# A change to a kernel

A Trainium2 kernel in raw Bass. Each change is traced through the code before it is run; then its result is given, and at the end why.

## The inputs

The reference program's inputs, by name, type and shape:

~~~text
x: float32 [12500, 16]
src: int32 [400000]
dst: int32 [400000]
edge_attr_8: float32 [400000, 8]
node_vec1: float32 [12500, 1]
L0_gnn_W1: float32 [16, 96]
L0_gnn_a_src1: float32 [3, 32]
L0_gnn_a_dst1: float32 [3, 32]
L0_gnn_b1: float32 [96]
L0_gnn_W2: float32 [96, 32]
L0_gnn_a_src2: float32 [1, 32]
L0_gnn_a_dst2: float32 [1, 32]
L0_gnn_b2: float32 [32]
L0_gnn_Wf: float32 [32, 16]
L0_gnn_bf: float32 [16]
L1_gnn_W1: float32 [16, 32]
L1_gnn_b1: float32 [32]
L1_gnn_gamma: float32 [32]
L1_gnn_beta: float32 [32]
L1_gnn_W2: float32 [32, 16]
L1_gnn_b2: float32 [16]
L2_gnn_W1: float32 [64, 32]
L2_gnn_b1: float32 [64]
L2_gnn_W2: float32 [16, 64]
L2_gnn_b2: float32 [16]
L3_gnn_W_msg_tp: float32 [16, 8, 16]
L3_gnn_W_msg_lin: float32 [16, 16]
L3_gnn_W_upd_tp: float32 [16, 16, 16]
L3_gnn_W_upd_lin: float32 [16, 16]
~~~

## The kernel

This version passes the check below. Parts that the changes do not touch are left out, as marked.

~~~python
import numpy as np
import concourse.bass as bass
from concourse import mybir
from contextlib import ExitStack
F32 = mybir.dt.float32
BF16 = mybir.dt.bfloat16
F16 = mybir.dt.float16
I32 = mybir.dt.int32
ALU = mybir.AluOpType
ACT = mybir.ActivationFunctionType
AX = mybir.AxisListType
P = 128
N, E = 12500, 400000
LANE = E // P
CH = 125
NCH = LANE // CH
PAIRS = NCH // 2
GRP = 5
NG = CH // GRP
DG = 4
DC = DG * GRP
SG = NG - DG
SC = SG * GRP
LS = NCH * SC
NT = 100
NP = NT * P
# ... lines 27 to 30 left out
PC = 40
PARTS, PART_T = 2, mybir.dt.float32r
NB = PC // BE
PCH = CH - PC
# ... lines 35 to 44 left out
        self.eng, self.sem, self.n, self.base, self.starts = eng, sem, 0, [], []
# ... lines 46 to 60 left out
def over_chunks(eng, body, chain=None, per=0):
    with eng.Fori(0, PAIRS) as j:
        if chain:
            chain.enter(j, 2 * per)
        body(2 * j, 0, j)
        body(2 * j + 1, 1, j)
        if chain:
            chain.leave(PAIRS, 2 * per)
    body(NCH - 1, 0, PAIRS)
# ... lines 70 to 75 left out
class Ctx:
    def __init__(self, nc, stack):
        self.nc, self.stack, self.count = nc, stack, 0
# ... lines 79 to 82 left out
    def sem(self, name):
        sem = self.stack.enter_context(self.nc.semaphore(name))
        self.stack.callback(self.nc.sync.sem_clear, sem)
        return sem
    def pool_dma_sem(self, name):
        sem = self.stack.enter_context(self.nc.semaphore(name))
# ... lines 89 to 91 left out
    def dram(self, name, shape, dt=F32):
        return self.nc.dram_tensor(name, shape, dt).ap()
def scope(k):
    return Ctx(k.nc, k.stack.enter_context(ExitStack()))
def node_linear(k, name, src, w, out, K, M):
    groups = NT // GRP
    with ExitStack() as st:
        c = Ctx(k.nc, st)
        stage = [c.sb(f"{name}_stage{b}", [P, GRP, K]) for b in range(2)]
# ... lines 101 to 103 left out
        staged, transposed, copied, product, evacuated = (
# ... lines 105 to 126 left out
            def _(a):
                def copy(n, b):
                    a.wait_ge(transposed, n + 1)
                    a.activation(tT[b][:, :], pT[b][:, 0:GRP * P], ACT.Copy).then_inc(copied, 1)
                with a.Fori(0, groups // 2) as j:
                    copy(2 * j, 0)
                    copy(2 * j + 1, 1)
# ... lines 134 to 172 left out
            def _(v):
                ch = Chain(v, step)
                ch(v.tensor_reduce(mean[:, :], x[:, :, :], axis=AX.X, op=ALU.add))
                ch(v.tensor_scalar(mean[:, :], mean[:, :], 1.0 / D, None, ALU.mult))
                ch(v.tensor_tensor(x[:, :, :], x[:, :, :], bc(mean[:, :], [P, NT, D], 2), ALU.subtract))
                ch(v.tensor_tensor(sq[:, :, :], x[:, :, :], x[:, :, :], ALU.mult))
                ch(v.tensor_reduce(var[:, :], sq[:, :, :], axis=AX.X, op=ALU.add))
                v.tensor_scalar(var[:, :], var[:, :], 1.0 / D, 1e-5, ALU.mult, ALU.add).then_inc(var_ready, 1)
                v.wait_ge(sd_ready, 1)
                ch(v.reciprocal(var[:, :], sd[:, :]))
                ch(v.tensor_tensor(out[:, :, :], x[:, :, :], bc(var[:, :], [P, NT, D], 2), ALU.mult))
            @block.scalar
            def _(a):
                a.wait_ge(var_ready, 1)
                a.activation(sd[:, :], var[:, :], ACT.Sqrt).then_inc(sd_ready, 1)
# ... lines 188 to 194 left out
            def _(v):
                ch = Chain(v, step)
                ch(v.tensor_tensor(x[:, :, :], x[:, :, :], bc(bias, shape, 1), ALU.add))
                v.tensor_scalar(tmp[:, :, :], x[:, :, :], 0.0, None, ALU.min).then_inc(neg, 1)
                ch(v.tensor_scalar(x[:, :, :], x[:, :, :], 0.0, SELU_SCALE, ALU.max, ALU.mult))
                v.wait_ge(exps, 1)
                ch(v.tensor_scalar(tmp[:, :, :], tmp[:, :, :], 1.0, SELU_ALPHA * SELU_SCALE,
                                   ALU.subtract, ALU.mult))
                ch(v.tensor_tensor(x[:, :, :], x[:, :, :], tmp[:, :, :], ALU.add))
            @block.scalar
            def _(a):
                a.wait_ge(neg, 1)
                a.activation(tmp[:, :, :], tmp[:, :, :], ACT.Exp).then_inc(exps, 1)
def store_nodes(k, name, parts, table):
    with ExitStack() as st:
        c = Ctx(k.nc, st)
        stored = c.sem(name + "_stored")
        with k.nc.Block() as block:
            @block.sync
            def _(s):
                at = 0
                view = table[0:NP, :].rearrange("(t p) f -> p t f", p=P)
                for part in parts:
                    w = part.shape[2]
                    s.dma_start(view[:, :, at:at + w], part).then_inc(stored, 16)
                    at += w
                s.wait_ge(stored, 16 * len(parts))
# ... lines 222 to 226 left out
            def _(v):
                body(v, Chain(v, step))
def lane_carries(k, name, last, F, order, op, scans):
    with ExitStack() as st:
# ... lines 231 to 237 left out
        got, sent = c.pool_dma_sem(name + "_got"), c.pool_dma_sem(name + "_sent")
        buf, table = k.lanes[0:P, 0:F], k.carried[0:P + 1, 0:F]
        scanned = 2 if op == ALU.add else 3
        with k.nc.Block() as block:
# ... lines 242 to 255 left out
            def _(g):
                g.indirect_dma_start(out=ends[:, :], out_offset=None, in_=scans[0:E, :],
                                     in_offset=bass.IndirectOffsetOnAxis(ap=order["mend_from"][:, 0:1], axis=0)
                                     ).then_inc(got, 16)
                g.wait_ge(step, scanned + 1)
                g.indirect_dma_start(out=scans, in_=ends[:, :], in_offset=None,
                                     out_offset=bass.IndirectOffsetOnAxis(ap=order["mend_to"][:, 0:1], axis=0)
                                     ).then_inc(sent, 16)
                g.wait_ge(sent, 16)
            @block.sync
            def _(s):
                with k.nc.allow_non_contiguous_dma("transpose of a small tile"):
                    s.dma_start(buf, last).then_inc(out_sem, 16)
                    s.wait_ge(out_sem, 16)
                    s.dma_start(T[:, :], buf.rearrange("p f -> f p")).then_inc(in_sem, 16)
                    s.dma_start(whole[:, :], order["whole_row"].to_broadcast([F, P])).then_inc(in_sem, 16)
                    s.wait_ge(step, scanned)
                    s.dma_start(table[0:P, :].rearrange("p f -> f p"), T[:, :]).then_inc(shifted, 16)
                    s.wait_ge(shifted, 16)
                    s.dma_start(carried[1:P, :], table[0:P - 1, :]).then_inc(back, 16)
def mend_tables(k, name, order, first_id):
    tab = k.dram(name + "_tab", [NP, 3])
    with ExitStack() as st:
# ... lines 279 to 281 left out
        to = c.sb(name + "_to", [P, 1])
# ... lines 283 to 289 left out
        got, step = c.pool_dma_sem(name + "_got"), c.sem(name + "_step")
        with k.nc.Block() as block:
            @block.gpsimd
            def _(g):
                g.indirect_dma_start(out=row[:, :], out_offset=None, in_=tab,
                                     in_offset=bass.IndirectOffsetOnAxis(ap=first_id[:, 0:1], axis=0)
                                     ).then_inc(got, 16)
            @block.vector
            def _(v):
                ch = Chain(v, step)
                v.wait_ge(got, 16)
                ch(v.tensor_copy(order["mend_from"][:, :], row[:, 0:1]))
                ch(v.tensor_tensor(row[:, 1:2], row[:, 1:2], k.part[:, :], ALU.is_equal))
                ch(v.tensor_tensor(row[:, 1:2], row[:, 1:2], row[:, 2:3], ALU.mult))
                ch(v.tensor_scalar(spare[:, :], k.part[:, :], float(E), None, ALU.add))
                ch(v.tensor_tensor(to[:, :], row[:, 0:1], spare[:, :], ALU.subtract))
                ch(v.tensor_tensor(to[:, :], to[:, :], row[:, 1:2], ALU.mult))
                ch(v.tensor_tensor(to[:, :], to[:, :], spare[:, :], ALU.add))
                ch(v.tensor_copy(order["mend_to"][:, :], to[:, :]))
def extract(k, name, scans, order, out, F, op):
    with ExitStack() as st:
# ... lines 311 to 313 left out
        staged, joined = ([c.sem(f"{name}_{s}{b}") for b in range(2)] for s in ("staged", "joined"))
        got = [c.pool_dma_sem(f"{name}_got{b}") for b in range(2)]
        shape = [P, XT, F]
        with k.nc.Block() as block:
            @block.gpsimd
            def _(g):
                def step(i, b, j):
                    g.wait_ge(joined[b], j + 1)
                    g.tensor_copy(si[b][:, :], order["end"][:, cols(i, XT)]).then_inc(staged[b], 1)
                    g.wait_ge(staged[b], j + 1)
                    g.nop(nofuse=True)
                    for t in range(XT):
                        g.indirect_dma_start(out=gs[b][:, t, :], out_offset=None, in_=scans[0:E, :],
                                             in_offset=bass.IndirectOffsetOnAxis(ap=si[b][:, t:t + 1], axis=0)
                                             ).then_inc(got[b], 16)
# ... lines 329 to 332 left out
            def _(v):
                for b in range(2):
                    v.sem_inc(joined[b], 1)
                def step(i, b, j):
                    v.wait_ge(got[b], (j + 1) * (16 * XT))
# ... lines 338 to 346 left out
def spread(k, name, values, F, table, first):
    view = table_view(k, F, E + NP)
    with ExitStack() as st:
# ... lines 350 to 352 left out
        staged = c.sem(name + "_staged")
        sent, got = c.pool_dma_sem(name + "_sent"), c.pool_dma_sem(name + "_got")
        with k.nc.Block() as block:
            @block.gpsimd
            def _(g):
                with g.Fori(0, NT // XT) as i:
                    g.tensor_copy(si[:, :], k.by_dst["begin"][:, cols(i, XT)]).then_inc(staged, 1)
                    g.tensor_copy(sv[:, :, :], values[:, cols(i, XT), :]).then_inc(staged, 1)
                    g.wait_ge(staged, 2 * i + 2)
                    g.nop(nofuse=True)
                    for t in range(XT):
                        g.indirect_dma_start(out=view, in_=sv[:, t, :], in_offset=None,
                                             out_offset=bass.IndirectOffsetOnAxis(ap=si[:, t:t + 1], axis=0)
                                             ).then_inc(sent, 16)
                    g.wait_ge(sent, (i + 1) * (16 * XT))
                    g.nop(nofuse=True)
                g.indirect_dma_start(out=first, out_offset=None, in_=table,
                                     in_offset=bass.IndirectOffsetOnAxis(ap=k.first_dst[:, 0:1], axis=0)
                                     ).then_inc(got, 16)
# ... lines 372 to 381 stand in the diff
            g.sem_inc(begun, 1)
# ... lines 383 to 410 stand in the diff
        t = Ctx(k.nc, st)
        iota_i = t.sb("iota_i", [P, P], I32)
        part_i = t.sb("part_i", [P, 1], I32)
        part_one = t.sb("part_one", [P, P])
        lane_first = t.sb("lane_first", [P, 1], I32)
        loaded, made, step, whole_out = (t.sem(s) for s in ("su_loaded", "su_made", "su_step", "su_whole"))
        xclear = t.sem("su_xclear")
        with k.nc.Block() as block:
            @block.sync
            def _(s):
                s.dma_start(c.dst_i[:, :], dst.rearrange("(p c) -> p c", p=P)).then_inc(loaded, 16)
                s.dma_start(c.src_i[:, :], src.rearrange("(p c) -> p c", p=P)).then_inc(loaded, 16)
                s.wait_ge(xclear, 2)
                with k.nc.allow_non_contiguous_dma("one value of each lane"):
                    s.dma_start(lane_first[1:P, :],
                                dst.rearrange("(p c) -> p c", p=P)[0:P - 1, LANE - 1:LANE]).then_inc(loaded, 16)
# ... lines 427 to 435 left out
            def _(g):
                g.iota(iota_i[:, :], pattern=[[1, P]], base=0, channel_multiplier=0).then_inc(step, 1)
                g.iota(part_i[:, :], pattern=[[0, 1]], base=0, channel_multiplier=1).then_inc(step, 1)
            @block.vector
            def _(v):
# ... lines 441 to 460 left out
                v.tensor_reduce(c.whole[:, :], c.keep_d[:, :], axis=AX.X, op=ALU.min).then_inc(made, 1)
# ... lines 462 to 494 left out
            def _(pe):
                pe.matmul(pt[:, 0:NT], k.before[:, :], counts[:, :], start=True, stop=True)
                pe.matmul(pt[:, NT:2 * NT], k.ones[:, :], counts[:, :], start=True, stop=True).then_inc(summed, 1)
            @block.gpsimd
            def _(g):
                g.iota(idx[:, :], pattern=[[P, NT]], base=E, channel_multiplier=1).then_inc(iotad, 1)
# ... lines 501 to 545 left out
def scan_chunk(v, ch, data, keep, carry, F, op=ALU.mult, op1=ALU.add, at=0):
# ... lines 547 to 553 left out
    return steps, max(n for _, n, _ in steps)
def histograms(k, c, name):
# ... lines 556 to 562 left out
    cleared, ready, used, counted, zero_made, zeroed = (
# ... lines 564 to 575 left out
    def vector(v, ch, i, q, b, landed):
        start, n, _ = steps[q]
        v.wait_ge(used, i * len(steps) + q + 1)
        for first in range(0, n, GRP):
# ... lines 580 to 583 left out
            for o, (lo, hi) in enumerate(digits_of):
                v.tensor_tensor(oh_lo[o][b][:, part, :], bc(lo[:, at], [P, m, P], 2),
                                bc(k.iota[:, :], [P, m, P], 1), ALU.is_equal).then_inc(ready, 1)
                v.tensor_tensor(oh_hi[o][b][:, part, :], bc(hi[:, at], [P, m, NT], 2),
                                bc(k.iota[:, 0:NT], [P, m, NT], 1), ALU.is_equal).then_inc(ready, 1)
    def vector_last(v):
        v.wait_ge(used, NCH * len(steps) + 2)
# ... lines 591 to 598 left out
    def tensor(pe, i, q, b):
        start, n, direct = steps[q]
        pe.wait_ge(ready, i * made[-1] + made[q])
# ... lines 602 to 629 left out
def gat_gather(k, name, table, F, heads, edges, maxes, carry, side):
    FX = F - heads
    with ExitStack() as st:
        c = Ctx(k.nc, st)
        G = [c.sb(f"{name}_G{b}", [P, CH, F]) for b in range(2)]
        S = [c.sb(f"{name}_S{b}", [P, CH, heads]) for b in range(2)]
        stage = [c.sb(f"{name}_stage{b}", [P, CH], I32) for b in range(2)]
        neg = c.sb(name + "_neg", [P, CH])
        side = side(k, c, name + "h")
        staged = [c.sem(f"{name}_staged{b}") for b in range(2)]
        got = [c.pool_dma_sem(f"{name}_got{b}") for b in range(2)]
        stored = [c.sem(f"{name}_stored{b}") for b in range(2)]
        scanned, step = c.sem(name + "_scanned"), c.sem(name + "_step")
        begun = c.sem(name + "_begun")
# ... lines 644 to 659 stand in the diff
                ch(v.memset(carry[:, 0:heads], -BIG))
                side.vector_first(v)
                def chunk(i, b, j):
                    side.vector_chunk(v, ch, i, b, lambda n: v.wait_ge(begun, i * NG + n // GRP + 1))
                    v.wait_ge(stored[b], (j + 1) * 32)
                    ch(v.tensor_scalar(neg[:, :], k.keep_d[:, cols(i)], 1.0, BIG, ALU.subtract, ALU.mult))
                    v.wait_ge(got[b], (j + 1) * (16 * CH))
                    for h in range(heads):
                        ch.loose(v.tensor_tensor_scan(S[b][:, :, h], neg[:, :], G[b][:, :, FX + h],
# ... lines 669 to 672 left out
                over_chunks(v, chunk, ch, 1 + heads + side.chained)
                side.vector_last(v)
            @block.tensor
            def _(pe):
                side.tensor_first(pe)
                over_chunks(pe, lambda i, b, j: side.tensor_chunk(pe, i, b))
            @block.scalar
            def _(a):
                side.scalar(a)
            @block.sync
# ... lines 683 to 694 stand in the diff
    FX = F - heads
    FO = heads * FX + heads
    with ExitStack() as st:
        c = Ctx(k.nc, st)
        G = [c.sb(f"{name}_G{b}", [P, CH, F]) for b in range(2)]
# ... lines 700 to 704 left out
        stored = [c.sem(f"{name}_stored{b}") for b in range(2)]
        scanned, step, logits, probs = (c.sem(name + s) for s in ("_scanned", "_step", "_logits", "_probs"))
        with k.nc.Block() as block:
            @block.sync
            def _(s):
                for b in range(2):
                    s.sem_inc(stored[b], 16)
                def load(i, b):
                    s.dma_start(G[b][:, :, :],
# ... lines 714 to 716 left out
                def chunk(i, b, j, more):
                    s.wait_ge(scanned, i + 1)
                    s.dma_start(rows(scans)[:, cols(i), :], W[b][:, :, :]).then_inc(stored[b], 16)
                    if more:
                        load(i + 2, b)
# ... lines 722 to 732 left out
            def _(v):
# ... lines 734 to 759 left out
                over_chunks(v, chunk, ch, 5 + 3 * heads + FO)
            @block.scalar
            def _(a):
                def chunk(i, b, j):
                    a.wait_ge(logits, i + 1)
                    a.activation(W[b][:, :, heads * FX:FO], W[b][:, :, heads * FX:FO], ACT.Exp).then_inc(probs, 1)
                over_chunks(a, chunk)
def gcn_gather(k, name, table, values, left, scans, carry, side):
    with ExitStack() as st:
        c = Ctx(k.nc, st)
        G = [c.sb(f"{name}_G{b}", [P, CH, D]) for b in range(2)]
        stage = [c.sb(f"{name}_stage{b}", [P, PCH], I32) for b in range(2)]
        staged = [c.sem(f"{name}_staged{b}") for b in range(2)]
        got = [c.pool_dma_sem(f"{name}_got{b}") for b in range(2)]
        stored = [c.sem(f"{name}_stored{b}") for b in range(2)]
        scanned, step = c.sem(name + "_scanned"), c.sem(name + "_step")
        side = side(k, c, name + "h")
        match = Match(k, c, name + "m", left)
        with k.nc.Block() as block:
# ... lines 779 to 785 stand in the diff
                ch(v.memset(carry[:, 0:D], 0.0))
                match.vector_first(v, ch, values)
                side.vector_first(v)
                def chunk(i, b, j):
                    match.heat(v, i, 0)
                    v.wait_ge(stored[b], (j + 1) * 16)
                    for m in range(max(NB + 1, side.groups)):
# ... lines 793 to 798 left out
                        if 1 <= m <= NB:
                            match.empty(v, G[b], i, m - 1)
                    v.wait_ge(match.emptied, (i + 1) * NB + 2)
                    v.wait_ge(got[b], (j + 1) * (16 * PCH))
                    for f in range(D):
                        ch.loose(v.tensor_tensor_scan(G[b][:, :, f], k.keep_d[:, cols(i)], G[b][:, :, f],
                                                      carry[:, f:f + 1], ALU.mult, ALU.add))
                    ch.wait()
                    v.tensor_copy(carry[:, 0:D], G[b][:, CH - 1, :]).then_inc(scanned, 1)
# ... lines 808 to 811 left out
            def _(pe):
                match.tensor_first(pe)
                side.tensor_first(pe)
                def chunk(i, b, j):
                    for m in range(max(NB + 1, side.groups)):
                        if m < side.groups:
                            side.tensor_rows(pe, i, side.ranges[0][0] + m)
                        if m < NB:
                            match.multiply(pe, i, m)
                        if 1 <= m <= NB:
                            match.collapse(pe, i, m - 1)
                        if m < side.groups:
                            side.tensor(pe, i, side.ranges[0][0] + m, False)
                over_chunks(pe, chunk)
            @block.scalar
            def _(a):
                side.scalar(a)
            @block.sync
# ... lines 830 to 847 stand in the diff
    per = 3
    steps = -(-SG // per)
    pB = [c.ps(f"{name}_pB{b}", [P, 2048]) for b in range(2)]
    junk = [c.sb(f"{name}_junk{g}", [P, (g + 1) * P]) for g in range(GRP)]
# ... lines 852 to 855 left out
    def vector(v, ch, i, q, b, landed):
        n = len(groups(q)) * GRP
        ch(v.tensor_copy(src_f[:, 0:n], k.src_i[:, bass.ds(i * CH + DC + q * per * GRP, n)]))
# ... lines 859 to 869 left out
        v.sem_inc(used, 1)
# ... lines 871 to 879 left out
    return LongSteps(vector, tensor, steps, steps + SG * (GRP + 1), tensor_first=lambda pe: pe.sem_inc(used, 2))
def count_before_group(k, c, name, q0, groups, table_in):
# ... lines 882 to 884 left out
    table = k.free_place
# ... lines 886 to 892 left out
    def vector(v, ch, i, q):
# ... lines 894 to 907 left out
        v.tensor_tensor(k.rank[:, at], r5[:, :], k.rank[:, at], ALU.add).then_inc(ranked, 1)
# ... lines 909 to 912 left out
    def tensor_rows(pe, i, q):
        for g in range(GRP):
            at = bass.ds(i * CH + q * GRP + g, 1)
# ... lines 916 to 918 left out
    def tensor(pe, i, q, direct):
# ... lines 920 to 922 left out
        for g in range(GRP):
            mm = pe.matmul(pR[:, g * NT:(g + 1) * NT], loT[:, g, :], table[:, :], start=True, stop=True)
# ... lines 925 to 928 left out
        mm.then_inc(added, 1)
    def scalar(a):
        with a.Fori(0, NCH * groups + 1) as n:
            a.wait_ge(added, n + 1)
# ... lines 933 to 941 stand in the diff
            g.nop(nofuse=True)
# ... lines 943 to 948 stand in the diff
        src_f = c.sb(name + "_src_f", [P, NCH, PC])
        turned = c.ps(name + "_turned", [PC, NCH * P])
        node = c.sb(name + "_node", [PC, NCH * P], I32)
        part = c.sb(name + "_part", [PC, NCH * P], I32)
        both = c.sb(name + "_both", [PC, 2, NCH * P], F16)
        staged, transposed, step, stored = (c.sem(name + s) for s in ("_staged", "_transposed", "_step", "_stored"))
        with k.nc.Block() as block:
            @block.tensor
            def _(pe):
                pe.wait_ge(staged, 1)
                for i in range(NCH):
                    mm = pe.transpose(turned[:, i * P:(i + 1) * P], src_f[:, i, :], k.ident[:, :])
                mm.then_inc(transposed, 1)
            @block.vector
            def _(v):
                ch = Chain(v, step)
                v.tensor_copy(src_f[:, :, :], k.src_i[:, :].rearrange("p (i c) -> p i c", c=CH)[:, :, PCH:CH]
                              ).then_inc(staged, 1)
                v.wait_ge(transposed, 1)
                ch(v.tensor_copy(node[:, :], turned[:, :]))
                ch(v.tensor_scalar(part[:, :], node[:, :], 7, MR - 1, ALU.logical_shift_right, ALU.bitwise_and))
                ch(v.tensor_copy(both[:, 1, :], part[:, :]))
                ch(v.tensor_scalar(part[:, :], node[:, :], 10, 7, ALU.logical_shift_right, ALU.logical_shift_left))
                ch(v.tensor_scalar(node[:, :], node[:, :], P - 1, None, ALU.bitwise_and))
                ch(v.tensor_tensor(both[:, 0, :], node[:, :], part[:, :], ALU.add))
            @block.sync
            def _(s):
                s.wait_ge(step, 6)
                for h in range(2):
                    s.dma_start(k.match[h].rearrange("i (c l) -> c i l", l=P),
                                both[:, h, :].rearrange("c (i l) -> c i l", l=P)).then_inc(stored, 16)
                s.wait_ge(stored, 32)
class Match:
# ... lines 982 to 988 left out
        self.first = c.sb(name + "_first", [P, MJ])
# ... lines 990 to 997 left out
    def vector_first(self, v, ch, values):
# ... lines 999 to 1012 left out
        v.sem_inc(self.masked, 2)
        v.sem_inc(self.emptied, 2)
    def tensor_first(self, pe):
        pe.sem_inc(self.multiplied, 2)
        pe.sem_inc(self.folded, 2)
        pe.wait_ge(self.split, 1)
    def load(self, s, i, m):
        at = slice(m * BE * P, (m + 1) * BE * P)
        for h in range(2):
            s.dma_start(self.row[:, h, at],
                        self.k.match[h][bass.ds(i, 1), at].to_broadcast([P, BE * P])).then_inc(self.rows_in[m], 16)
# ... lines 1024 to 1065 left out
class DirectSums:
# ... lines 1067 to 1090 left out
    def vector(self, v, k, M, i, d, b):
# ... lines 1092 to 1099 left out
        v.tensor_tensor(self.wide[b][:, :, :], bc(self.oh_hi[b][:, :], [P, NT, D], 2),
                        M[:, bass.ds(d, 1), 0:D].to_broadcast([P, NT, D]), ALU.mult).then_inc(self.made, 1)
    def tensor(self, pe, i, d, b):
        pe.wait_ge(self.made, (i * DC + d) * 2 + 2)
        self.products(pe, b, False)
    def vector_last(self, v, out):
        v.wait_ge(self.added, NCH * DC + 2)
# ... lines 1107 to 1109 left out
def release_messages(g, b, j, sent, mfree):
    g.wait_ge(sent[b], (j + 1) * (16 * SC))
    g.nop(nofuse=True).then_inc(mfree[b], 1)
def sheaf_edges(k, name, table, scans, messages, first, carry, w1, b1, w2, b2, direct, wide):
    F = D + 1
    with ExitStack() as st:
        c = Ctx(k.nc, st)
        G = [c.sb(f"{name}_G{b}", [P, CH, F]) for b in range(2)]
        X = [c.sb(f"{name}_X{b}", [P, CH, F]) for b in range(2)]
        M = [c.sb(f"{name}_M{b}", [P, CH, F]) for b in range(2)]
        O = c.sb(name + "_O", [P, CH, D])
        stage = [c.sb(f"{name}_stage{b}", [P, CH], I32) for b in range(2)]
        rstage = [c.sb(f"{name}_rstage{b}", [P, SC], I32) for b in range(2)]
# ... lines 1123 to 1135 left out
        staged = [c.sem(f"{name}_staged{b}") for b in range(2)]
        rstaged = [c.sem(f"{name}_rstaged{b}") for b in range(2)]
        got = [c.pool_dma_sem(f"{name}_got{b}") for b in range(2)]
        free = [c.sem(f"{name}_free{b}") for b in range(2)]
        sent = [c.pool_dma_sem(f"{name}_sent{b}") for b in range(2)]
        mfree = [c.sem(f"{name}_mfree{b}") for b in range(2)]
        loaded = [c.sem(f"{name}_loaded{b}") for b in range(2)]
        stored = c.sem(name + "_stored")
        messaged, scanned, step, paired, transposed, copied, hidden, relued, vectored, evacuated = (
            c.sem(name + s) for s in ("_messaged", "_scanned", "_step", "_paired", "_transposed", "_copied",
                                      "_hidden", "_relued", "_vectored", "_evacuated"))
        HALF = GRP * P // 2
# ... lines 1148 to 1161 stand in the diff
                    gather(2 * j + 2, 0, j + 1)
                    release_messages(g, 0, j, sent, mfree)
                    scatter(2 * j + 1, 1, j)
# ... lines 1165 to 1171 stand in the diff
                scatter(NCH - 1, 0, PAIRS)
                g.wait_ge(sent[0], 16 * SC * (PAIRS + 1))
            @block.vector
            def _(v):
                for b in range(2):
                    v.sem_inc(free[b], 1)
# ... lines 1178 to 1183 left out
                def reflect(out, y, n):
                    tmp = T[:, :, 1, :]
                    ch(v.tensor_tensor(tmp, y, V[:, :, n, :], ALU.mult))
                    ch(v.tensor_reduce(dot[:, :], tmp, axis=AX.X, op=ALU.add))
                    ch(v.tensor_tensor(dot[:, :], dot[:, :], dots[:, :, n], ALU.mult))
                    take_off(out, y, n, dot[:, :])
                def chunk(i, b, j, direct_before):
# ... lines 1191 to 1195 left out
                    v.wait_ge(got[b], (j + 1) * (16 * CH))
# ... lines 1197 to 1200 left out
                    def evacuate(q):
                        v.wait_ge(vectored, i * NG + q + 1)
# ... lines 1203 to 1214 left out
                    def group_step(q, half=None):
                        v.wait_ge(transposed, i * NG + q + 1)
                        pair_group(q + 1)
                        v.wait_ge(evacuated, i * NG + q)
# ... lines 1219 to 1223 left out
                    v.wait_ge(transposed, i * NG + 1)
# ... lines 1225 to 1237 left out
                    v.wait_ge(evacuated, i * NG + (NG - 1))
                    group_dots(NG - 2)
                    evacuate(NG - 1)
                    v.wait_ge(evacuated, (i + 1) * NG)
# ... lines 1242 to 1247 left out
                    if direct_before:
                        v.wait_ge(sums.made, i * (2 * DC))
                    A = T[:, :, 0, :]
                    v.wait_ge(mfree[b], j + 1)
# ... lines 1252 to 1280 left out
            def _(pe):
                def chunk(i, direct_before):
# ... lines 1283 to 1301 left out
                    def group_step(q, d=None, half=0):
# ... lines 1303 to 1306 left out
                        pe.wait_ge(copied, i * NG + q + 2)
# ... lines 1308 to 1316 left out
                    pe.wait_ge(evacuated, i * NG + (NG - 1))
# ... lines 1318 to 1323 left out
                with pe.Fori(0, DC // 2) as m:
                    sums.tensor(pe, NCH - 1, 2 * m, 0)
                    sums.tensor(pe, NCH - 1, 2 * m + 1, 1)
            @block.scalar
            def _(a):
# ... lines 1329 to 1335 left out
                def chunk(i, b, j):
                    copy(i * NG)
                    with a.Fori(0, NG - 1) as q:
                        relu(i * NG + q)
                        copy(i * NG + q + 1)
                    relu(i * NG + (NG - 1))
                over_chunks(a, chunk)
            @block.sync
# ... lines 1344 to 1363 stand in the diff
        c = Ctx(k.nc, st)
        G = [c.sb(f"{name}_G{b}", [P, SC, F]) for b in range(2)]
        O = [c.sb(f"{name}_O{b}", [P, SC, D]) for b in range(2)]
        prev = c.sb(name + "_prev", [P, 1])
        loaded = [c.sem(f"{name}_loaded{b}") for b in range(2)]
        stored = [c.sem(f"{name}_stored{b}") for b in range(2)]
# ... lines 1370 to 1372 left out
        with k.nc.Block() as block:
            @block.sync
            def _(s):
                for b in range(2):
                    s.sem_inc(stored[b], 16)
                if find_keep:
                    s.wait_ge(cleared, 1)
                    with k.nc.allow_non_contiguous_dma("one value of each lane"):
                        s.dma_start(prev[1:P, :], rows(messages, LS)[0:P - 1, LS - 1, D:D + 1]).then_inc(prevd, 16)
                def load(i, b):
                    s.dma_start(G[b][:, :, :], rows(messages, LS)[:, cols(i, SC), :]).then_inc(loaded[b], 16)
                def chunk(i, b, j, more):
                    s.wait_ge(scanned, i + 1)
                    s.dma_start(rows(scans, LS)[:, cols(i, SC), :], O[b][:, :, :]).then_inc(stored[b], 16)
                    if more:
                        load(i + 2, b)
# ... lines 1389 to 1403 left out
            def _(v):
# ... lines 1405 to 1409 left out
                def chunk(i, b, j):
# ... lines 1411 to 1422 left out
                    v.tensor_copy(carry[:, 0:D], O[b][:, SC - 1, :]).then_inc(scanned, 1)
                    v.wait_ge(scanned, i + 1)
                over_chunks(v, chunk, ch, D + extra)
                if find_keep:
                    v.tensor_reduce(k.whole[:, :], k.keep_s[:, :], axis=AX.X, op=ALU.min).then_inc(whole, 1)
def product_edges(k, name, attr, messages, first, w, direct, wide):
    with ExitStack() as st:
# ... lines 1430 to 1432 left out
        M = [c.sb(f"{name}_M{b}", [P, CH, D]) for b in range(2)]
        rstage = [c.sb(f"{name}_rstage{b}", [P, SC], I32) for b in range(2)]
# ... lines 1435 to 1440 left out
        rstaged = [c.sem(f"{name}_rstaged{b}") for b in range(2)]
        sent = [c.pool_dma_sem(f"{name}_sent{b}") for b in range(2)]
        mfree = [c.sem(f"{name}_mfree{b}") for b in range(2)]
        loaded = [c.sem(f"{name}_loaded{b}") for b in range(2)]
        dfree, used, step, outered, transposed, copied, product, silued = (
            c.sem(name + s) for s in ("_dfree", "_used", "_step", "_outered", "_transposed", "_copied",
                                      "_product", "_silued"))
        norm = 1.0 / float(np.float32(np.sqrt(D * DE)))
        with k.nc.Block() as block:
            @block.gpsimd
            def _(g):
# ... lines 1452 to 1458 stand in the diff
                    scatter(2 * j + 1, 1, j)
                    release_messages(g, 1, j, sent, mfree)
                scatter(NCH - 1, 0, PAIRS)
                g.wait_ge(sent[0], 16 * SC * (PAIRS + 1))
            @block.vector
            def _(v):
                ch = Chain(v, step)
                ch(v.memset(begin[:, :], 0.0))
                def chunk(i, b, j):
# ... lines 1468 to 1472 left out
                    def outer_products(q):
                        at = bass.ds(q * GRP, GRP)
                        v.wait_ge(transposed, i * NG + q + 1)
# ... lines 1476 to 1480 left out
                    v.wait_ge(silued, i * NG + DG)
# ... lines 1482 to 1487 left out
                    v.wait_ge(sums.made, (i + 1) * (2 * DC))
                    v.wait_ge(outered, (i + 1) * NG)
                    v.sem_inc(dfree, 1)
                    v.sem_inc(used, 1)
                v.sem_inc(dfree, 2)
# ... lines 1493 to 1496 left out
            def _(pe):
                pe.sem_inc(transposed, 1)
# ... lines 1499 to 1510 left out
                def chunk(i, b, j):
                    with pe.Fori(0, DG + 1) as q:
                        transpose(i * NG + q)
                        multiply(i * NG + q)
                    with pe.Fori(0, DC // 2) as m:
                        for half in range(2):
                            n = i * NG + 2 * m + (DG + 1 + half)
                            transpose(n)
                            sums.tensor(pe, i, 2 * m + half, half)
                            multiply(n)
                sums.tensor_first(pe)
                over_chunks(pe, chunk)
            @block.scalar
            def _(a):
                def chunk(i, b, j):
                    a.wait_ge(mfree[b], j + 1)
                    a.wait_ge(dfree, i + 1)
                    a.nop(nofuse=True)
                    with a.Fori(0, NG) as q:
                        n = i * NG + q
# ... lines 1531 to 1533 left out
                        a.activation(M[b][:, bass.ds(q * GRP, GRP), :],
                                     pM[:, 0:GRP * D].rearrange("p (g d) -> p g d", g=GRP), ACT.Silu,
                                     scale=norm).then_inc(silued, 1)
                over_chunks(a, chunk)
            @block.sync
            def _(s):
# ... lines 1540 to 1554 stand in the diff
        k.src_i = k.sb("src_i", [P, LANE], I32)
        k.keep_d = k.sb("keep_d", [P, LANE])
        k.ident = k.sb("ident", [P, P])
        k.iota = k.sb("iota", [P, P])
        k.part = k.sb("part", [P, 1])
        k.before = k.sb("before", [P, P])
# ... lines 1561 to 1566 left out
        k.first_dst = k.sb("first_dst", [P, 1], I32)
# ... lines 1568 to 1571 left out
        first = k.sb("first", [P, SPREAD_F])
        k.by_dst = new_order(k, "by_dst")
        k.by_src = new_order(k, "by_src")
        k.lanes = k.dram("lanes", [P, 51])
        k.spread_buf = k.dram("spread_buf", [SPREAD_SIZE])
        scan16 = k.dram("scan16", [E + P, D])
        k.match = [k.dram(f"match{h}", [NCH, PC * P], F16) for h in range(2)]
        k.carried = k.dram("carried", [P + 1, 51])
        tab16 = k.dram("tab16", [NP, D])
        tab16b = k.dram("tab16b", [NP, D])
# ... lines 1582 to 1587 stand in the diff
            c = Ctx(nc, s12)
            with ExitStack() as s0:
                k.dst_i = Ctx(nc, s0).sb("dst_i", [P, LANE], I32)
                setup(k, x, src, dst)
                digits(k, "ds", k.src_i, k.src_lo, k.src_hi)
            match_rows(k, "mr")
            with ExitStack() as s2:
                k.h2 = Ctx(nc, s2).sb("h2", [P, NT, C2 + 2])
                gat1(k, w, dst, carry, first, y)
# ... lines 1597 to 1602 stand in the diff
        with nc.Block() as block:
            @block.sync
            def _(s):
                s.dma_start(out[0:FULL * P, :].rearrange("(t p) f -> p t f", p=P),
                            k.x[:, 0:FULL, :]).then_inc(stored, 16)
                s.dma_start(out[FULL * P:N, :], k.x[0:REST, FULL, :]).then_inc(stored, 16)
                s.wait_ge(stored, 32)
def load_small(k, name, copies):
    with ExitStack() as st:
        loaded = Ctx(k.nc, st).sem(name + "_loaded")
        with k.nc.Block() as block:
            @block.sync
            def _(s):
                with k.nc.allow_non_contiguous_dma("small weights"):
                    for dst, src in copies:
                        s.dma_start(dst, src).then_inc(loaded, 16)
                s.wait_ge(loaded, 16 * len(copies))
def row_bc(ap, n=P):
    return ap.rearrange("(a f) -> a f", a=1).to_broadcast([n, ap.shape[0]])
def gat1(k, w, dst, carry, first, y):
    nc = k.nc
    F = D + H1
# ... lines 1625 to 1708 left out
            def _(a):
                a.wait_ge(logits, 1)
                a.activation(pself[:, :, :], pself[:, :, :], ACT.Exp).then_inc(probs, 1)
# ... lines 1712 to 1727 left out
def gat2(k, w, carry, first, y):
    nc = k.nc
    F = C2 + 1
# ... lines 1731 to 1762 left out
def root_inverse(k, name, src, out, floor):
    with ExitStack() as st:
        c = Ctx(k.nc, st)
        t = c.sb(name + "_t", [P, NT])
        ready, rooted, done = c.sem(name + "_ready"), c.sem(name + "_rooted"), c.sem(name + "_done")
        with k.nc.Block() as block:
            @block.vector
            def _(v):
                v.tensor_scalar(t[:, :], src, floor, None, ALU.max).then_inc(ready, 1)
                v.wait_ge(rooted, 1)
                v.reciprocal(out, t[:, :]).then_inc(done, 1)
            @block.scalar
            def _(a):
                a.wait_ge(ready, 1)
                a.activation(t[:, :], t[:, :], ACT.Sqrt).then_inc(rooted, 1)
# ... lines 1778 to 1821 left out
def batch_norm_relu(k, name, h, b1, gamma, beta, HG):
    with ExitStack() as st:
# ... lines 1824 to 1829 left out
        step, ready, summed, rooted = (c.sem(name + s) for s in ("_step", "_ready", "_summed", "_rooted"))
# ... lines 1831 to 1833 left out
            def _(pe):
                for n in range(2):
                    pe.wait_ge(ready, n + 1)
                    pe.matmul(pS[:, n * HG:(n + 1) * HG], k.ones[:, :], part[:, :],
                              start=True, stop=True).then_inc(summed, 1)
            @block.scalar
            def _(a):
                a.wait_ge(ready, 3)
                a.activation(var[:, :], var[:, :], ACT.Sqrt).then_inc(rooted, 1)
# ... lines 1843 to 1889 left out
            ch(v.tensor_tensor(xd[:, :, D], k.by_dst["count"][:, :], k.by_src["count"][:, :], ALU.add))
# ... lines 1891 to 1917 left out
def product(k, w, carry, first, y, scan16, messages, attr):
# ... lines 1919 to 1922 left out
    with ExitStack() as st:
# ... lines 1924 to 1956 left out
        with ExitStack() as s3:
            c3 = Ctx(nc, s3)
            summed, silued = c3.sem("pa_summed"), c3.sem("pa_silued")
            with nc.Block() as block:
                @block.vector
                def _(v):
                    v.tensor_tensor(u[:, :, :], u[:, :, :], y[:, :, :], ALU.add).then_inc(summed, 1)
                @block.scalar
                def _(a):
                    a.wait_ge(summed, 1)
                    a.activation(u[:, :, :], u[:, :, :], ACT.Silu, scale=norm_upd).then_inc(silued, 1)
# ... lines 1968 to 1994 left out
~~~

## The check

Each version is built for the chip and then run in the instruction-level simulator with its race detector on. The run must end, and the outputs must be finite and agree with the reference within bounds. A version can fail by a data race, a semaphore race, a deadlock, NaN or inf, wrong values, a read of memory that it has not written, or a refusal by the build. The simulator fills memory that was never written with NaN and refuses most reads of bytes that still belong to an earlier tile.

## Change 1, to the kernel above

~~~diff
--- before.py
+++ after.py
@@ -372,10 +372,9 @@
                 g.wait_ge(got, 16)
 def table_view(k, F, n):
     return k.spread_buf[0:n * F].rearrange("(r f) -> r f", f=F)
-def gather_column_loop(g, k, i, j, b, table, G, stage, staged, freed, credit, got, index, count=CH, begun=None):
+def gather_column_loop(g, i, j, b, table, G, stage, staged, freed, credit, got, count=CH, begun=None):
     g.wait_ge(freed[b], (j + 1) * credit)
-    g.tensor_copy(stage[b][:, 0:count], index[:, bass.ds(i * CH, count)]).then_inc(staged[b], 1)
-    g.wait_ge(staged[b], j + 1)
+    g.wait_ge(staged[b], (j + 1) * 16)
     g.nop(nofuse=True)
     for t in range(count):
         if begun and t % GRP == 0:
@@ -383,28 +382,8 @@
         g.indirect_dma_start(out=G[b][:, t, :], out_offset=None, in_=table,
                              in_offset=bass.IndirectOffsetOnAxis(ap=stage[b][:, t:t + 1], axis=0)
                              ).then_inc(got[b], 16)
-AHEAD = 5
-def stage_first(g, stage, staged, index, count=CH):
-    g.tensor_copy(stage[0][:, 0:count], index[:, 0:count]).then_inc(staged[0], count - AHEAD)
-def gather_and_stage(g, i, j, b, table, G, stage, staged, freed, credit, got, index, count=CH, begun=None, first=False,
-                     last=False):
-    g.wait_ge(freed[b], (j + 1) * credit)
-    g.wait_ge(staged[b], (j + 1) * (count - AHEAD))
-    g.nop(nofuse=True)
-    for t in range(count):
-        if t == AHEAD and not first and not last:
-            g.wait_ge(got[1 - b], (j + b) * (16 * count))
-            g.nop(nofuse=True)
-        if t >= AHEAD and not last:
-            n = count - AHEAD
-            start, stop = (t - AHEAD) * count // n, (t - AHEAD + 1) * count // n
-            g.tensor_copy(stage[1 - b][:, start:stop], index[:, bass.ds((i + 1) * CH + start, stop - start)]
-                          ).then_inc(staged[1 - b], 1)
-        if begun and t % GRP == 0:
-            g.sem_inc(begun, 1)
-        g.indirect_dma_start(out=G[b][:, t, :], out_offset=None, in_=table,
-                             in_offset=bass.IndirectOffsetOnAxis(ap=stage[b][:, t:t + 1], axis=0)
-                             ).then_inc(got[b], 16)
+def load_indices(s, index, stage, staged, i, b, first=0, count=CH):
+    s.dma_start(stage[b][:, 0:count], index[:, bass.ds(i * CH + first, count)]).then_inc(staged[b], 16)
 def setup(k, x, src, dst):
     c = k
     with ExitStack() as st:
@@ -644,16 +623,8 @@
         with k.nc.Block() as block:
             @block.gpsimd
             def _(g):
-                def chunk(i, b, j, first=False, last=False):
-                    gather_and_stage(g, i, j, b, table, G, stage, staged, stored, 32, got, k.src_i, begun=begun,
-                                     first=first, last=last)
-                stage_first(g, stage, staged, k.src_i)
-                chunk(0, 0, 0, first=True)
-                with g.Fori(0, PAIRS - 1) as j:
-                    chunk(2 * j + 1, 1, j)
-                    chunk(2 * j + 2, 0, j + 1)
-                chunk(NCH - 2, 1, PAIRS - 1)
-                chunk(NCH - 1, 0, PAIRS, last=True)
+                over_chunks(g, lambda i, b, j: gather_column_loop(
+                    g, i, j, b, table, G, stage, staged, stored, 32, got, begun=begun))
             @block.vector
             def _(v):
                 ch = Chain(v, step)
@@ -683,12 +654,20 @@
             def _(s):
                 for b in range(2):
                     s.sem_inc(stored[b], 32)
-                def chunk(i, b, j):
+                    load_indices(s, k.src_lanes, stage, staged, b, b)
+                def chunk(i, b, more=True):
                     s.wait_ge(scanned, i + 1)
+                    if more:
+                        load_indices(s, k.src_lanes, stage, staged, i + 2, b)
                     s.dma_start(edges.rearrange("p (c f) -> p c f", f=F)[:, cols(i), :],
                                 G[b][:, :, :]).then_inc(stored[b], 16)
                     s.dma_start(rows(maxes)[:, cols(i), :], S[b][:, :, :]).then_inc(stored[b], 16)
-                over_chunks(s, chunk)
+                with s.Fori(0, PAIRS - 1) as j:
+                    chunk(2 * j, 0)
+                    chunk(2 * j + 1, 1)
+                chunk(NCH - 3, 0)
+                chunk(NCH - 2, 1, False)
+                chunk(NCH - 1, 0, False)
                 s.wait_ge(stored[0], 32 * (PAIRS + 2))
                 s.wait_ge(stored[1], 32 * (PAIRS + 1))
 def gat_weigh(k, name, F, heads, edges, scans, first, carry):
@@ -779,7 +758,7 @@
             @block.gpsimd
             def _(g):
                 over_chunks(g, lambda i, b, j: gather_column_loop(
-                    g, k, i, j, b, table, G, stage, staged, stored, 16, got, k.src_i, PCH))
+                    g, i, j, b, table, G, stage, staged, stored, 16, got, PCH))
             @block.vector
             def _(v):
                 ch = Chain(v, step)
@@ -830,18 +809,23 @@
             def _(s):
                 for b in range(2):
                     s.sem_inc(stored[b], 16)
-                def chunk(i, b, more=True):
+                    load_indices(s, k.src_lanes, stage, staged, b, b, 0, PCH)
+                def chunk(i, b, more=True, index=True):
                     if more:
                         for m in range(NB):
                             match.reload(s, i, m)
                     s.wait_ge(scanned, i + 1)
+                    if index:
+                        load_indices(s, k.src_lanes, stage, staged, i + 2, b, 0, PCH)
                     s.dma_start(rows(scans)[:, cols(i), :], G[b][:, :, :]).then_inc(stored[b], 16)
                 for m in range(NB):
                     match.load(s, 0, m)
-                with s.Fori(0, PAIRS) as j:
+                with s.Fori(0, PAIRS - 1) as j:
                     chunk(2 * j, 0)
                     chunk(2 * j + 1, 1)
-                chunk(NCH - 1, 0, False)
+                chunk(NCH - 3, 0)
+                chunk(NCH - 2, 1, True, False)
+                chunk(NCH - 1, 0, False, False)
                 s.wait_ge(stored[0], 16 * (PAIRS + 2))
                 s.wait_ge(stored[1], 16 * (PAIRS + 1))
 def count_in_group(k, c, name):
@@ -933,9 +917,8 @@
             a.activation(table[:, :], pT[:, 0:NT], ACT.Copy).then_inc(copied, 1)
     return Side(vector, tensor, 3, [(q0, q0 + groups, False)], tensor_first=tensor_first, scalar=scalar,
                 tensor_rows=tensor_rows)
-def scatter_column_loop(g, k, i, j, b, view, M, stage, staged, ready, sent, parts=1):
-    g.tensor_copy(stage[b][:, :], k.rank[:, bass.ds(i * CH + DC, SC)]).then_inc(staged[b], 1)
-    g.wait_ge(staged[b], j + 1)
+def scatter_column_loop(g, i, j, b, view, M, stage, staged, ready, sent, parts=1):
+    g.wait_ge(staged[b], (j + 1) * 16)
     for t in range(SC):
         if parts == 1 and t == 0 or parts > 1 and t % GRP == 0:
             g.wait_ge(ready, i + 1 if parts == 1 else i * NG + (DG + t // GRP + 1))
@@ -943,6 +926,14 @@
         g.indirect_dma_start(out=view, in_=M[b][:, DC + t, :], in_offset=None,
                              out_offset=bass.IndirectOffsetOnAxis(ap=stage[b][:, t:t + 1], axis=0)
                              ).then_inc(sent[b], 16)
+def store_ranks(k):
+    with ExitStack() as st:
+        stored = Ctx(k.nc, st).sem("sr_stored")
+        with k.nc.Block() as block:
+            @block.sync
+            def _(s):
+                s.dma_start(k.rank_lanes, k.rank[:, :]).then_inc(stored, 16)
+                s.wait_ge(stored, 16)
 def match_rows(k, name):
     with ExitStack() as st:
         c = Ctx(k.nc, st)
@@ -1148,14 +1139,13 @@
         with k.nc.Block() as block:
             @block.gpsimd
             def _(g):
-                def gather(i, b, j, first=False, last=False):
-                    gather_and_stage(g, i, j, b, table, G, stage, staged, free, 1, got, k.src_i, first=first, last=last)
+                def gather(i, b, j):
+                    gather_column_loop(g, i, j, b, table, G, stage, staged, free, 1, got)
                 def scatter(i, b, j):
-                    scatter_column_loop(g, k, i, j, b, messages, M, rstage, rstaged, messaged, sent)
+                    scatter_column_loop(g, i, j, b, messages, M, rstage, rstaged, messaged, sent)
                 for b in range(2):
                     g.sem_inc(mfree[b], 1)
-                stage_first(g, stage, staged, k.src_i)
-                gather(0, 0, 0, first=True)
+                gather(0, 0, 0)
                 with g.Fori(0, PAIRS - 1) as j:
                     gather(2 * j + 1, 1, j)
                     scatter(2 * j, 0, j)
@@ -1165,7 +1155,7 @@
                     release_messages(g, 1, j, sent, mfree)
                 gather(NCH - 2, 1, PAIRS - 1)
                 scatter(NCH - 3, 0, PAIRS - 1)
-                gather(NCH - 1, 0, PAIRS, last=True)
+                gather(NCH - 1, 0, PAIRS)
                 release_messages(g, 0, PAIRS - 1, sent, mfree)
                 scatter(NCH - 2, 1, PAIRS - 1)
                 release_messages(g, 1, PAIRS - 1, sent, mfree)
@@ -1344,20 +1334,28 @@
             def _(s):
                 s.sem_inc(stored, 16)
                 def load(i, b):
+                    load_indices(s, k.src_lanes, stage, staged, i, b)
                     s.dma_start(X[b][:, :, :], rows(table_view(k, F, E))[:, cols(i), :]).then_inc(loaded[b], 16)
-                def chunk(i, b, j, more):
+                def load_ranks(i, b, j):
+                    s.wait_ge(mfree[b], j + 1)
+                    load_indices(s, k.rank_lanes, rstage, rstaged, i, b, DC, SC)
+                def chunk(i, b, more, ranks=None):
                     s.wait_ge(scanned, i + 1)
                     s.dma_start(rows(scans)[:, cols(i), :], O[:, :, :]).then_inc(stored, 16)
                     if more:
                         load(i + 2, b)
+                    if ranks:
+                        load_ranks(*ranks)
                 load(0, 0)
                 load(1, 1)
+                load_ranks(0, 0, 0)
+                load_ranks(1, 1, 0)
+                chunk(0, 0, True)
                 with s.Fori(0, PAIRS - 1) as j:
-                    chunk(2 * j, 0, j, True)
-                    chunk(2 * j + 1, 1, j, True)
-                chunk(NCH - 3, 0, PAIRS - 1, True)
-                chunk(NCH - 2, 1, PAIRS - 1, False)
-                chunk(NCH - 1, 0, PAIRS, False)
+                    chunk(2 * j + 1, 1, True, (2 * j + 2, 0, j + 1))
+                    chunk(2 * j + 2, 0, True, (2 * j + 3, 1, j + 1))
+                chunk(NCH - 2, 1, False, (NCH - 1, 0, PAIRS))
+                chunk(NCH - 1, 0, False)
                 s.wait_ge(stored, 16 * (NCH + 1))
 def src_order_scan(k, name, messages, scans, carry, F, find_keep):
     with ExitStack() as st:
@@ -1452,7 +1450,7 @@
                 for b in range(2):
                     g.sem_inc(mfree[b], 1)
                 def scatter(i, b, j):
-                    scatter_column_loop(g, k, i, j, b, messages, M, rstage, rstaged, silued, sent, NG)
+                    scatter_column_loop(g, i, j, b, messages, M, rstage, rstaged, silued, sent, NG)
                 with g.Fori(0, PAIRS) as j:
                     scatter(2 * j, 0, j)
                     release_messages(g, 0, j, sent, mfree)
@@ -1540,15 +1538,23 @@
                 def load(i, b):
                     s.dma_start(X[b][:, :, :], rows(table_view(k, D, E))[:, cols(i), :]).then_inc(loaded[b], 16)
                     s.dma_start(A[b][:, :, :], rows(attr)[:, cols(i), :]).then_inc(loaded[b], 16)
+                def load_ranks(i, b, j):
+                    s.wait_ge(mfree[b], j + 1)
+                    load_indices(s, k.rank_lanes, rstage, rstaged, i, b, DC, SC)
                 def next_load(i, b):
                     s.wait_ge(used, i + 1)
                     load(i + 2, b)
                 load(0, 0)
                 load(1, 1)
+                load_ranks(0, 0, 0)
+                load_ranks(1, 1, 0)
                 with s.Fori(0, PAIRS - 1) as j:
                     next_load(2 * j, 0)
+                    load_ranks(2 * j + 2, 0, j + 1)
                     next_load(2 * j + 1, 1)
+                    load_ranks(2 * j + 3, 1, j + 1)
                 next_load(NCH - 3, 0)
+                load_ranks(NCH - 1, 0, PAIRS)
 def program(nc, x, src, dst, attr, w, out):
     with ExitStack() as st:
         k = Ctx(nc, st)
@@ -1582,6 +1588,8 @@
         messages = k.dram("messages", [P * LS, D + 1])
         messages2 = k.dram("messages2", [P * LS, D])
         k.rank = k.sb("rank", [P, LANE], I32)
+        k.src_lanes = src.rearrange("(p c) -> p c", p=P)
+        k.rank_lanes = k.dram("rank_lanes", [P, LANE], I32)
         k.src_lo, k.src_hi = (k.sb(n, [P, LANE], BF16) for n in ("src_lo", "src_hi"))
         k.src_direct = k.sb("src_direct", [P, NT])
         with ExitStack() as s12:
@@ -1597,6 +1605,7 @@
                 gat2(k, w, carry, first, y)
             gcn(k, w, carry, y, scan16, tab16, tab16b)
         k.keep_s = k.sb("keep_s", [P, LS])
+        store_ranks(k)
         sheaf(k, w, carry, first, y, scan16, messages)
         product(k, w, carry, first, y, scan16, messages2, attr)
         stored = k.sem("out_stored")
~~~

### Trace

1. Hunks in order.
- `gather_column_loop` loses `k` and `index`. Its Pool copy into `stage` becomes `g.wait_ge(staged[b], (j + 1) * 16)`.
- `stage_first` and `gather_and_stage` go. `load_indices` arrives, a sync-queue DMA into `stage[b]` adding 16 to `staged[b]`.
- `gat_gather`: Pool loop becomes `over_chunks`; sync loads indices for chunk i+2 and its loop is split.
- `gcn_gather`: the same with 85 columns, plus an `index` flag.
- `scatter_column_loop` drops its copy from `k.rank`. `store_ranks` writes `k.rank` to `k.rank_lanes`.
- `sheaf_edges` and `product_edges`: sync loads `stage` and/or `rstage`; new waits on `mfree`.
- `program`: names `src_lanes` and `rank_lanes`; calls `store_ranks` after `gcn`.

2. Constants. LANE = 3125, NCH = 25, PAIRS = 12, DC = 20, SC = 105, PCH = 85. Buffer 0 serves 13 chunks and buffer 1 serves 12.

3. Signatures. The calls in `gat_gather`, `gcn_gather` and `sheaf_edges` give `g, i, j, b, table, G, stage, staged, freed, credit, got`, with `begun` by keyword and `PCH` as `count`. Both scatter calls drop `k`. No printed use of a removed function remains. The kept `g.sem_inc(begun, 1)` still gives 25 increments a chunk, matching `begun, i * NG + n // GRP + 1`.

4. `gat_gather` counts. Chunks 0 and 1 are loaded before the loop. The loop, j = 0..10, handles chunks 0..21 and loads 2..23; `chunk(NCH - 3, 0)` is chunk 22 and loads 24; chunks 23 and 24 load nothing. So `staged[0]` reaches 208, which Pool wants at j = 12, and `staged[1]` reaches 192, wanted at j = 11. The final `stored[0]` wait is 448: 32 at the start plus 13 times 32. Counts agree.

5. Can the DMA for chunk 2 overwrite `stage[0]` while gathers of chunk 0 read it? Sync waits `scanned, 1`. Vector passes `v.wait_ge(got[b], (j + 1) * (16 * CH))` inside that chunk before its scans, and the sync store was already ordered behind those scans by `scanned`. All 125 gathers have therefore completed. The Trainium skill says two in-flight DMAs sharing a semaphore can blur counts; here load 2 on `staged[0]` is issued only after load 0 was consumed, so one is in flight per semaphore.

6. Can `gat_gather` lock? Gather i needs `stored[b]` from chunk i-2 and the index load behind `scanned` of chunk i-2. Both depend only on vector finishing i-2. Vector's `begun` waits on chunk i follow from that gather starting. No backward edge exists.

7. `gcn_gather`. Loads 0 and 1 precede the match loads. Chunks 0..21 load 2..23; chunk 22 loads 24; chunk 23 keeps `more=True`, so reloads still run for chunks 0..23 as they did in the old loop of 12 pairs. Each load covers `i * CH` for 85 columns, the old range, into `[P, PCH]`. `v.wait_ge(got[b], (j + 1) * (16 * PCH))` precedes the scan and the `scanned` increment, so overwriting is ordered. The body of `match.reload` is left out; its order against `scanned` within a chunk is unchanged. Closed on the printed lines.

8. Are the bytes in `src_lanes` those of `src_i`? Setup does `s.dma_start(c.src_i[:, :], src.rearrange("(p c) -> p c", p=P))`: the same view, on the sync queue. The Trainium skill makes a casting DMA Pool-only, so `src` is int32-like in this passing transfer and the new DMA into an I32 tile has no cast. Printed uses of `src_i` after that are reads.

9. `sheaf_edges` index loads. `load(i, b)` now also fills `stage[b]`. Loads are 0, 1, then 2 from `chunk(0, 0, True)`; loop trip j loads 2j+3 and 2j+4, reaching 24 at j = 10. Chunks 23 and 24 load nothing. Overwriting stage for i+2 follows `scanned, i + 1`, and the vector chunk contains `v.wait_ge(got[b], (j + 1) * (16 * CH))`. The increment line of `scanned` is left out, but the same credit already guards the `X[b]` reload.

10. `sheaf_edges` ranks. `load_ranks(0, 0, 0)` and `(1, 1, 0)` wait for `mfree` 1, given by Pool's initial increments. At j = 0, `chunk(1, ...)` loads ranks 2 after `mfree[0] >= 2`. That comes from `release_messages(g, 0, 0, ...)`, after `sent[0]` reaches 16*105, so all scatters of chunk 0 have used `rstage[0]`. The last is rank 24 after `mfree[0] >= 13`, from release j = 11. Ranks on buffer 0 are 0, 2..24, on buffer 1 are 1, 3..23: 13 and 12 loads, matching `(j + 1) * 16`.

11. Does sync waiting on `mfree` form a cycle? Take j = 5. In `chunk(11)`, sync stores O, loads 13, then waits `mfree[0] >= 7`. Pool must run gather(12), then release(0, 5). Gather 12's indices were loaded by chunk 10, earlier on sync; scatter 10's ranks by chunk 9. In `chunk(12)`, sync waits `scanned` 13; vector needs gather 12 and `mfree[0] >= 7`, both available. It then loads 14 and waits `mfree[1] >= 7`, from release(1, 5), after scatter 11, whose ranks chunk 10 loaded. Gather 13 comes later, with indices from chunk 11. At the end, chunk 23 waits for release(0, 11), behind gather 24, loaded in chunk 22. Each edge points backward; no cycle.

12. Removed waits in scatter. Formerly the wait on `staged` preceded the loop; it still does. At t = 0 the `ready` wait follows and `g.nop(nofuse=True)` stands before the indirect DMAs in both forms. The gather keeps its nop too.

13. `product_edges`. Trip j loads inputs 2j+2 after `used`, then ranks 2j+2 after release(0, j), then inputs 2j+3 and ranks 2j+3 after release(1, j). Pool runs scatter(2j), release(0, j), scatter(2j+1), release(1, j); ranks for 2j+1 were loaded one trip before. `used >= 2j+1` already follows the scalar work of chunk 2j, and chunk 2j+1 has its inputs, so the wait delays but does not cycle. The last load is rank 24 after release(0, 11). Totals are 13 and 12.

14. `rank_lanes` order. `store_ranks` waits for its 16 before its block ends, and its single DMA precedes every rank load. `k.rank` gets its last printed write in the counting sides; whether an omitted line in the sheaf code alters it is not visible. The DMA is SBUF to DRAM, I32 both sides, 128 rows of 12500 bytes. No SBUF is added.

15. Does `store_ranks` read unwritten bytes? It reads all 3125 columns. Printed counting begins at `i * CH + DC`, so columns 0..19 of each chunk have no printed writer, and the initialising lines, if any, are left out. If unwritten, those bytes are a NaN fill copied as int32. `load_ranks` takes `DC, SC`, i.e. columns 20..124, so they never reach a scatter index or arithmetic. No wrong value follows; a check that objects to the raw int32 copy itself would fail here as an unwritten read. This stays open.

16. Weighing. Counts, buffer reuse and wait cycles close. The riskiest new access is the whole-tile store in step 15; consumption is closed by `load_indices(s, k.rank_lanes, rstage, rstaged, i, b, DC, SC)`, while the copy itself is a residual risk of an unwritten read. Forecast: the version more likely passes, and an unwritten read is the first alternative.

Verdict before the run: it passes the check (chance of passing: 66 in 100).

### Result

The version read memory that it had not written, or went out of bounds.

~~~text
RuntimeError: Attempt to read data for sbuf tensor rank (id: 44) accessed memory that's partially uninitialized
~~~

## Trying a fix

Step 15 found this fault: the sbuf tensor `rank` in the message is the source of the `store_ranks` copy, and "partially uninitialized" likely means columns 0 to 19 of each chunk. The copy must take only `DC:CH`, the columns that `load_ranks` later reads.

~~~diff
--- before.py
+++ after.py
@@ -933,5 +933,6 @@
             @block.sync
             def _(s):
-                s.dma_start(k.rank_lanes, k.rank[:, :]).then_inc(stored, 16)
+                s.dma_start(k.rank_lanes.rearrange("p (i c) -> p i c", c=CH)[:, :, DC:CH],
+                            k.rank[:, :].rearrange("p (i c) -> p i c", c=CH)[:, :, DC:CH]).then_inc(stored, 16)
                 s.wait_ge(stored, 16)
 def match_rows(k, name):
~~~

Both sides now name 128 by 25 by 105 elements, and every `load_ranks` window lies inside that range, so the unwritten columns are neither copied nor loaded. The single increment of 16 still meets its wait. The remaining risk is a rank column finished only in left-out `sheaf` code, or a later fault that the early stop hid; the counts and orders of steps 9 to 13 make the latter unlikely. Chance of passing: 84 in 100.

The patched version passed the check.

The run confirms that a copy limited to `DC:CH` clears the check, the simulator's only; the patched version was not run on a chip. The patch cures the fault: the unwritten columns are no longer read. It adds no order and gives up no part of the change, and no other printed place widens a read this way. The patch drops only columns 0 to 19 of each chunk from the read, and the read then passes, so the unwritten bytes of the message lie among those columns, which the try called only likely. Whether every one of them lacks a writer rests on left-out lines.

## Why change 1 failed

The rule comes from the check, which lists a read of memory that the version has not written, whether or not the value is used. Before the change, the Pool copy took `k.rank[:, bass.ds(i * CH + DC, SC)]`, a slice that starts after the direct columns of each chunk, and so kept clear of them.

By the code a chip would not be harmed (not run): the only printed reads of `rank_lanes`, through `load_indices`, take that same slice, so the stray values would reach no index.

The trace in hindsight. Step 15 reached the exact read and then left it open: "a check that objects to the raw int32 copy itself would fail here". It allowed that harmless consumption might excuse the read, but the stated check needs no consumer. The removed slice, the counting that starts at the same column and the new `k.rank[:, :]` together showed a widened read. Step 16 then ranked a pass above it.

Step 13 also overstates: `used` is said to follow the scalar work of the chunk, but the printed wait on that work is `silued, i * NG + DG`, only the first 4 of the chunk's 25 groups. Its absence of a cycle does not depend on that. The load, release and wait counts in steps 4, 7, 10 and 13 recount correctly, and the passing run of the patched version shows no second fault behind the first.

To carry over. When a slice-wise read of a buffer becomes one copy of the whole tensor, compare the bytes it reads with those written by then: this simulator refuses the unwritten ones even if nothing uses them afterwards.
